# A change to a kernel

A Trainium2 kernel in Tile. Each change is traced through the code before it is run; then its result is given, and at the end why.

## The inputs

From the reference program:

~~~python
kernel_name = 'mk_gnn_ffn_d4_gnn_r32_0f6aa9'
~~~

The reference program's inputs, by name, type and shape:

~~~text
x: float32 [3125, 256]
src: int32 [53125]
dst: int32 [53125]
edge_attr_64: float32 [53125, 64]
edge_type_8: int32 [53125]
L0_gnn_g0: float32 [256]
L0_gnn_b0: float32 [256]
L0_gnn_W1a: float32 [256, 256]
L0_gnn_b1a: float32 [256]
L0_gnn_g1: float32 [256]
L0_gnn_bt1: float32 [256]
L0_gnn_W1b: float32 [256, 256]
L0_gnn_b1b: float32 [256]
L0_gnn_W2a: float32 [256, 256]
L0_gnn_b2a: float32 [256]
L0_gnn_g2: float32 [256]
L0_gnn_bt2: float32 [256]
L0_gnn_W2b: float32 [256, 256]
L0_gnn_b2b: float32 [256]
L0_ffn_W_fx: float32 [256, 512]
L0_ffn_b_fx: float32 [512]
L0_ffn_W_x: float32 [256, 512]
L0_ffn_b_x: float32 [512]
L0_ffn_W_slice: float32 [64, 64]
L0_ffn_b_slice: float32 [64]
L0_ffn_W_q: float32 [64, 64]
L0_ffn_W_k: float32 [64, 64]
L0_ffn_W_v: float32 [64, 64]
L0_ffn_W_out: float32 [512, 256]
L0_ffn_b_out: float32 [256]
L0_ffn_temperature: float32 [1, 8, 1, 1]
L1_gnn_W: float32 [256, 256]
L1_gnn_att_src: float32 [4, 64]
L1_gnn_att_dst: float32 [4, 64]
L1_gnn_bias: float32 [256]
L1_gnn_lin_w: float32 [256, 256]
L1_gnn_lin_b: float32 [256]
L1_ffn_Wr: float32 [256, 8]
L1_ffn_br: float32 [8]
L1_ffn_ln_g: float32 [8, 256]
L1_ffn_ln_b: float32 [8, 256]
L1_ffn_W1: float32 [8, 256, 1024]
L1_ffn_b1: float32 [8, 1024]
L1_ffn_W2: float32 [8, 1024, 256]
L1_ffn_b2: float32 [8, 256]
L2_gnn_W1: float32 [256, 576]
L2_gnn_b1: float32 [256]
L2_gnn_W2: float32 [256, 256]
L2_gnn_b2: float32 [256]
L2_gnn_W_ih: float32 [768, 256]
L2_gnn_b_ih: float32 [768]
L2_gnn_W_hh: float32 [768, 256]
L2_gnn_b_hh: float32 [768]
L2_ffn_router_w: float32 [32, 256]
L2_ffn_router_b: float32 [32]
L2_ffn_W1: float32 [32, 256, 64]
L2_ffn_b1: float32 [32, 64]
L2_ffn_W2: float32 [32, 64, 256]
L2_ffn_b2: float32 [32, 256]
L3_gnn_basis: float32 [4, 256, 256]
L3_gnn_w_comp: float32 [8, 4]
L3_gnn_bias: float32 [256]
L3_ffn_router_w1: float32 [256, 128]
L3_ffn_router_b1: float32 [128]
L3_ffn_router_w2: float32 [128, 6]
L3_ffn_router_b2: float32 [6]
L3_ffn_expert_w1: float32 [6, 256, 256]
L3_ffn_expert_b1: float32 [6, 256]
L3_ffn_expert_w2: float32 [6, 256, 256]
L3_ffn_expert_b2: float32 [6, 256]
L3_ffn_expert_w3: float32 [6, 256, 256]
L3_ffn_expert_b3: float32 [6, 256]
~~~

## The kernel

This version passes the check below. Parts that the changes do not touch are left out, as marked.

~~~python
from contextlib import ExitStack
import concourse.bass as bass
import concourse.tile as tile
from concourse import mybir
from concourse.masks import make_identity
from concourse._compat import with_exitstack
F32 = mybir.dt.float32
F32R = mybir.dt.float32r
BF16 = mybir.dt.bfloat16
FP16 = mybir.dt.float16
I32 = mybir.dt.int32
U32 = mybir.dt.uint32
AF = mybir.ActivationFunctionType
ALU = mybir.AluOpType
AX = mybir.AxisListType
PSUM = bass.MemoryType.PSUM
DRAM = bass.MemoryType.DRAM
N = 3125
E = 53125
D = 256
P = 128
NT = 25
NP = NT * P
# ... lines 24 to 27 left out
ET = 416
EP = ET * P
# ... lines 30 to 36 stand in the diff
@with_exitstack
def graph_kernel(ctx: ExitStack, tc: tile.TileContext, a: dict, out: bass.AP):
    nc = tc.nc
    def pool_of(**kw):
        return tc.tile_pool(reuse_waits="tile", **kw)
    const = ctx.enter_context(pool_of(name="const", bufs=1))
# ... lines 43 to 53 left out
    def phase(run, nw, nv=1):
        with pool_of(name="wpool", bufs=nw) as held["w"], pool_of(name="vpool", bufs=nv) as held["v"]:
# ... lines 56 to 87 left out
    def scatter(tab, idx, src, add=True):
# ... lines 89 to 93 left out
    X = const.tile([P, NT, D], F32, name="X", tag="X")
    def load_x():
        nc.sync.dma_start(X, a["x"].rearrange("(t p) f -> p t f", p=P))
    ident = const.tile([P, P], F32, name="ident", tag="ident")
    make_identity(nc, ident)
    before = const.tile([P, P], F32, name="before", tag="before")
# ... lines 100 to 106 left out
    gids = const.tile([P, 64], F32, name="gids", tag="gids")
    nc.gpsimd.iota(gids, pattern=[[1, 64]], base=0, channel_multiplier=0,
                   allow_small_or_imprecise_dtypes=True)
# ... lines 110 to 115 left out
    ones = const.tile([P, P], F32, name="ones", tag="ones")
# ... lines 117 to 119 left out
    ident_b = const.tile([P, P], BF16, name="ident_b", tag="ident_b")
# ... lines 121 to 130 left out
    nc.gpsimd.iota(lane_f, pattern=[[1, P]], base=0, channel_multiplier=0, allow_small_or_imprecise_dtypes=True)
    number = const.tile([P, NT], F32, name="number", tag="number")
    nc.gpsimd.iota(number, pattern=[[P, NT]], base=1, channel_multiplier=1, allow_small_or_imprecise_dtypes=True)
# ... lines 134 to 136 left out
    nc.gpsimd.iota(trash, pattern=[[0, 1]], base=TRASH, channel_multiplier=1,
                   allow_small_or_imprecise_dtypes=True)
    lane_b = const.tile([P, P], BF16, name="lane_b", tag="lane_b")
    nc.gpsimd.iota(lane_b, pattern=[[1, P]], base=0, channel_multiplier=0, allow_small_or_imprecise_dtypes=True)
    iota = const.tile([P, 64], F32, name="iota", tag="iota")
    nc.gpsimd.iota(iota, pattern=[[1, 64]], base=0, channel_multiplier=0,
                   allow_small_or_imprecise_dtypes=True)
    def clear(tab, rows=None):
        w = tab.shape[1]
        if rows is not None:
            nc.sync.dma_start(tab[rows[0]:rows[1], :], zero[:, :w])
# ... lines 148 to 154 stand in the diff
        mv = sm.tile([P, NT, 2], F32, name="mv", tag=f"{tag}mv")
        for j in range(n):
            nc.vector.bn_stats(st[:, j, :], src[:, j, :])
# ... lines 158 to 165 left out
    def turn(dst, src, n, psum, tag="pT"):
# ... lines 167 to 187 left out
        row = pool.tile([P, CH * P], F32, name="row", tag="row")
        r = rowf[s]
        nc.sync.dma_start(row, bass.AP(tensor=r.tensor, offset=r.offset + c * CH * P,
                                       ap=[[0, P], [1, CH * P]]))
# ... lines 192 to 206 left out
        with pool_of(name="edge", bufs=2) as pool, pool_of(name="epsum", bufs=4, space=PSUM) as psum:
# ... lines 208 to 212 left out
                    ps = psum.tile([P, width], F32, name="ps", tag="ps")
# ... lines 214 to 226 left out
    def split(hi, lo, src, cast=None):
# ... lines 228 to 231 left out
    def put_rows(tab, idx, src, rows, add=False):
# ... lines 233 to 241 left out
    def prefix(work, v, n, name):
        s = 1
        while s < n:
            o = work.tile(list(v.shape), F32, name=name, tag=f"{name}{s % 3}")
            nc.vector.tensor_tensor(o[:, s:, :], v[:, s:, :], v[:, :n - s, :], ALU.add)
            nc.vector.tensor_copy(o[:, :s, :], v[:, :s, :])
# ... lines 248 to 270 stand in the diff
        nc.vector.tensor_tensor(out.rearrange("p n (l k) -> p n l k", k=2),
                                lane[:, :k].rearrange("p (l k) -> p l k", k=2)[:, None].to_broadcast(pair),
                                e2.unsqueeze(2).to_broadcast(pair), ALU.is_equal)
    def running(work, oh, K):
        o4 = oh.rearrange("p (b t) k -> p b t k", b=4)
        n = ECT // 4
        run = work.tile([P, 4, n, K], oh.dtype, name="run", tag="run")
# ... lines 278 to 289 left out
        half = work.tile([P, ECT, h], oh.dtype, name="half", tag="half")
# ... lines 291 to 294 left out
    def sort_edges(work, psum, state):
        key2, total, row, base, beyond, sel = (state[k] for k in ("key2", "total", "row", "base", "beyond", "sel"))
        K = 2 * NT
        def chunk(c):
            cs = slice(c * ECT, (c + 1) * ECT)
            js = slice(AT[c], AT[c] + SPAN)
            oh = work.tile([P, ECT, K], BF16, name="oh", tag="oh")
            lanes(oh, key2[:, cs, :], ECT)
            run, part = running(work, oh, K)
            g = [work.tile([P, SPAN, NT], BF16, name=f"g{k}", tag=f"g{k}") for k in range(2)]
            grid = [P, SPAN, NT]
            for k in range(2):
# ... lines 307 to 313 stand in the diff
            nc.scalar.copy(pf.rearrange("p j i -> p (j i)"), ps[:, :SPAN * NT])
            nc.vector.tensor_tensor(total[:, js, :], total[:, js, :], g[0], ALU.add)
            before_ = work.tile([P, 2, NT], F32, name="before", tag="before")
# ... lines 317 to 331 left out
            nc.vector.tensor_tensor(row[:, cs], r, o[:, 0, :], ALU.add)
        return chunk
# ... lines 334 to 340 stand in the diff
            nc.sync.dma_start(si[:, k, :].rearrange("p (c t) -> p c t", c=EC),
                              a[f"{s}_run"][0:EP].rearrange("(c p t) -> p c t", c=EC, p=P))
        eti = work.tile([P, ET], I32, name="eti", tag="eti")
        nc.sync.dma_start(eti.rearrange("p (c t) -> p c t", c=EC),
                          a["etype_run"].rearrange("(c p t) -> p c t", c=EC, p=P))
        at = work.tile([P, 2, EC], F32, name="at", tag="at")
        for c in range(EC):
            nc.vector.memset(at[:, 0, c:c + 1], float(AT[c]))
            nc.vector.memset(at[:, 1, c:c + 1], float(FROM[c]))
        total = keep.tile([P, NT, NT], BF16, name="total", tag="total")
# ... lines 351 to 358 stand in the diff
            return v.rearrange("p (c t) -> p c t", c=EC)
        first = by_chunk(dt)[:, :, 0]
# ... lines 361 to 368 left out
        et = state["et"]
        nc.vector.tensor_copy(et, eti)
        row = state["row"]
        sel = keep.tile([P, EC, 2, SPAN], BF16, name="sel", tag="sel")
# ... lines 373 to 380 left out
        base = state["base"]
        beyond = state["beyond"]
        bad = work.tile([P, ET], F32, name="bad", tag="bad")
        nc.vector.tensor_single_scalar(bad, rel, 1.0, op=ALU.is_gt)
        nc.vector.scalar_tensor_tensor(bad, rel, 0.0, bad, op0=ALU.is_lt, op1=ALU.max)
        nc.vector.tensor_tensor(by_chunk(rel), by_chunk(dt), at[:, 0, :].unsqueeze(2).to_broadcast([P, EC, ECT]), ALU.subtract)
# ... lines 387 to 392 stand in the diff
        nc.vector.tensor_scalar(beyond, st, -1.0, float(NT - P * NS_ - FAR), op0=ALU.mult, op1=ALU.add)
        nc.vector.tensor_tensor(beyond, beyond, bad, ALU.mult)
        nc.vector.tensor_scalar(beyond, beyond, float(FAR), None, op0=ALU.add)
        def rest():
            nx = work.tile([P, ET], I32, name="nx", tag="si")
            nc.sync.dma_start(by_chunk(nx), a["dst_run"][1:EP + 1].rearrange("(c p t) -> p c t", c=EC, p=P))
            w = work.tile([P, ET], F32, name="w", tag="bad")
            nc.vector.tensor_single_scalar(nx, nx, 7, op=ALU.arith_shift_right)
            nc.vector.tensor_copy(w, nx)
            nc.vector.tensor_tensor(w, dt, w, ALU.is_gt)
            nc.vector.tensor_reduce(doubt[:, 3:4], w, AX.X, ALU.max)
            lob = work.tile([P, ET], BF16, name="lob", tag="hi")
            nc.vector.tensor_copy(lob, lo[:, 1, :])
            nc.sync.dma_start(drow[0, 0:EP].rearrange("(c p t) -> p c t", c=EC, p=P), by_chunk(lob))
            tail = work.tile([P, WT], F32, name="tail", tag="tail")
            nc.vector.memset(tail, 0.0)
# ... lines 409 to 434 stand in the diff
        nc.sync.dma_start(rec[:, :, 4:RE], a["attr_run"].rearrange("(c p t) f -> c p t f", c=EC, p=P)[c, :, t:t + EH])
        return rec
    def send_edges(rec, c, state):
        for t in range(c * ECT, (c + 1) * ECT):
            s = put_rows(etab, state["row"][:, t:t + 1], rec[:, t, :], NS_ * P)
            tc.declare_no_dep(s.ins, group="edges", reason="distinct rows")
            tc.declare_no_dep(s.ins, group="ends", reason="rows of other targets")
# ... lines 442 to 448 stand in the diff
    def turn_split(dst, src, n, psum, tag="pT"):
# ... lines 450 to 456 left out
    def split_weight(pool, work, src, name):
        n = src.shape[1]
        raw = work.tile([P, KC, n], F32, name="raw", tag=f"raw{n}")
        nc.sync.dma_start(raw, src.rearrange("(c p) n -> p c n", p=P))
        w = halves(pool, [P, KC, n], name)
        split(*w, raw)
        return w
    def split_row(pool, work, src, name):
        n = src.shape[1]
        raw = work.tile([2, n], F32, name="rawr", tag=f"rawr{n}")
        nc.sync.dma_start(raw, bass.AP(tensor=src.tensor, offset=src.offset, ap=[[0, 2], [1, n]]))
# ... lines 468 to 474 left out
    def batch_scale(st, g, b, n=1):
# ... lines 476 to 494 left out
        st = pool.tile([P, KC, 7, 6], F32, name="x0s", tag="x0s")
# ... lines 496 to 522 left out
    def count_block(work, psum, g, i, A):
        t, n = GRP[g]
        pa = psum.tile([P, 512], F32, name="pa", tag="pa")
        v = ends.rearrange("p (j i) k d -> p j i k d", i=SL)
        o = work.tile([P, 2, 5, P], BF16, name="oab", tag="oab")
        own = t <= i < t + n
        for k in range(2):
            lanes(o[:, k, :n, :], v[:, t:t + n, i, k, :], n)
            if own:
                lanes(o[:, k, n:n + 1, :], v[:, i, NT:SL, k, :], 1)
        for j in range(n):
            pairs = [(o[:, 0, j, :], o[:, 1, j, :])]
            if i == t + j:
                pairs += [(ident_b, ident_b), (o[:, 0, n, :], o[:, 1, n, :])]
# ... lines 537 to 542 stand in the diff
        for i in range(NT):
            A = block(i)
            for m in range(KC):
                for k in range(2):
                    mm = nc.tensor.matmul(pz[m][:, :n * P], lhsT=u[k][:, i, m * P:(m + 1) * P], rhs=A,
                                          start=(i == 0 and k == 0), stop=(i == NT - 1 and k == 1))
        for m in range(KC):
            nc.scalar.activation(zT[:, m, t * P:(t + n) * P], pz[m][:, :n * P], AF.Identity, bias=bias[:, m:m + 1])
            node_stats(st, m, g, zT)
        return mm
    def gin_hidden(pool, work, zT, st, gam, bet):
# ... lines 554 to 556 left out
        def group(t, n):
            ns = slice(t * P, (t + n) * P)
            for m in range(KC):
                nc.scalar.activation(zT[:, m, ns], zT[:, m, ns], AF.Relu, bias=sc[:, m, 1:2], scale=sc[:, m, 0:1])
            hs = halves(work, [P, KC, 512], "hz")
# ... lines 562 to 634 stand in the diff
                hidden = gin_hidden(pool, work, zT, st, v["g1"], v["bt1"])
                for t, n in GRP:
# ... lines 637 to 647 left out
            with pool_of(name="gn", bufs=1) as npool, \
# ... lines 649 to 671 stand in the diff
                with tc.issue_after(five[1].ins):
                    window_targets()
                hidden = gin_hidden(npool, work, zT, st, v["g2"], v["bt2"])
                for t, n in GRP:
                    hs = hidden(t, n)
                    for j in range(n):
                        js = slice(j * P, (j + 1) * P)
# ... lines 679 to 682 left out
    NQ, QT = 2 * NT, 10
    qtab = table("by_source", NQ * QT * P, RE)
    def empty_sources(z):
        for k in range(25):
            nc.sync.dma_start(qtab.rearrange("(p k b r) w -> p k b (r w)", p=P, k=25, r=QT)[:, k],
                              z[:, None, :].to_broadcast([P, 2, QT * RE]))
    def source_ends(s2, work):
        si = work.tile([P, 2, ET], I32, name="si2", tag="si")
        for k, s in enumerate(("src", "dst")):
            nc.sync.dma_start(si[:, k, :].rearrange("p (c t) -> p c t", c=EC),
                              a[f"{s}_run"][0:EP].rearrange("(c p t) -> p c t", c=EC, p=P))
        hi = work.tile([P, ET], I32, name="hi2", tag="hi")
        half = work.tile([P, ET], F32, name="half2", tag="bad")
        nc.vector.tensor_single_scalar(hi, si[:, 0, :], 6, op=ALU.arith_shift_right)
        nc.vector.tensor_copy(half, hi)
        nc.vector.tensor_copy(s2["key2"], half.unsqueeze(2).to_broadcast([P, ET, 2]))
        nc.vector.tensor_scalar(s2["base"], half, float(QT * P), None, op0=ALU.mult)
        nc.vector.tensor_single_scalar(hi, si[:, 0, :], 63, op=ALU.bitwise_and)
        nc.vector.tensor_copy(s2["beyond"], hi)
        nc.vector.tensor_copy(s2["et"], si[:, 1, :])
    def sort_sources(s2, pool):
        K = NQ
        total = pool.tile([P, K], F32, name="total2", tag="total2", bufs=1)
        nc.vector.memset(total, 0.0)
        def chunk(c, work, psum):
            cs = slice(c * ECT, (c + 1) * ECT)
            oh = work.tile([P, ECT, K], FP16, name="oh", tag="oh")
            lanes(oh, s2["key2"][:, cs, :], ECT)
# ... lines 711 to 717 stand in the diff
            nc.vector.tensor_tensor(run, run, part[:, 0:4, :].unsqueeze(2).to_broadcast([P, 4, ECT // 4, K]), ALU.add)
            rk = pick_sum(work, run, oh, K)
            o = work.tile([P, 2, ECT], F32, name="off", tag="off")
            nc.vector.tensor_scalar(o[:, 0, :], rk, float(QT * P), float(FAR), op0=ALU.is_ge, op1=ALU.mult)
            nc.vector.tensor_tensor(o[:, 1, :], rk, s2["base"][:, cs], ALU.add)
            nc.vector.tensor_tensor(s2["row"][:, cs], o[:, 0, :], o[:, 1, :], ALU.add)
            if c == EC - 1:
                w = work.tile([P, ET], F32, name="w2", tag="bad")
                nc.vector.tensor_copy(w, s2["row"])
# ... lines 727 to 729 left out
    def send_sources(pool, s2):
        n = 4 * EC
        recs = [record(pool, h) for h in range(2)]
        done = iter(range(n))
        def send():
            for _ in range(4):
                h = next(done)
                if h + 2 < n:
                    recs.append(record(pool, h + 2))
                hs = slice(h * EH, (h + 1) * EH)
                rec = recs[h]
                nc.gpsimd.memset(rec[:, :, 2:4], 0.0)
                nc.gpsimd.tensor_copy(rec[:, :, 0:1], s2["beyond"][:, hs].unsqueeze(2))
                nc.gpsimd.tensor_copy(rec[:, :, 1:2], s2["et"][:, hs].unsqueeze(2))
                for t in range(EH):
                    apart(put_rows(qtab, s2["row"][:, h * EH + t:h * EH + t + 1], rec[:, t, :], NQ * QT * P), id(qtab))
        return send
# ... lines 747 to 750 left out
        with pool_of(name="msg", bufs=1) as keep, pool_of(name="mw", bufs=1) as wp:
# ... lines 752 to 788 left out
                raw = wp.tile([64, D], F32, name="raw", tag="raw")
# ... lines 790 to 805 left out
                    rec = work.tile([P, QT, RE + 64], F32, name="rec", tag="rec", bufs=3)
                    nc.sync.dma_start(rec[:, :, 0:RE], qtab[h * QT * P:(h + 1) * QT * P, :].rearrange("(t p) w -> p t w", p=P))
                    g = work.tile([P, QT, D], F32, name="g", tag="g", bufs=3)
                    to = work.tile([P, QT], I32, name="to", tag="to", bufs=3)
# ... lines 810 to 816 left out
                    lo = work.tile([64, QT, P], F32R, name="lo", tag="lo")
# ... lines 818 to 824 left out
                    pa = psum.tile([64, 512], F32, name="pa", tag="pa")
                    for q in range(0, QT, 2):
                        ps = psum.tile([P, 2, D], F32, name="ps", tag="ps")
# ... lines 828 to 872 left out
        for src, places in ((be, ([(rows, 0), (rows, 2)], [(rows, 1)])), (bi, ([(rows, 3)], [(rows, 4)])),
                            (bh, ([(tail, 0)], [(tail, 1)]))):
# ... lines 875 to 917 left out
    GH = D + 8
# ... lines 919 to 926 stand in the diff
                nc.scalar.copy(r[:n, :], pt[:n, :])
                nc.sync.dma_start(erow[k, s * P:(s + n) * P].rearrange("(s r) -> s r", r=P), r[:n, :])
                yield
# ... lines 930 to 934 left out
    def window_start(j):
        return nc.values_load(starts[0:1, j:j + 1], engines=(mybir.EngineType.SP,), min_val=0, max_val=EP,
                              skip_runtime_bounds_check_because="clamped when computed")
    def window_load(out, src, r):
        nc.sync.dma_start(out, src[bass.ds(r, WT * P)].rearrange("(t p) -> p t", p=P))
    def window_targets():
        with pool_of(name="wto", bufs=1) as pool:
            to = pool.tile([P, NT, WT], I32, name="to", tag="to")
            for j in range(NT):
                window_load(to[:, j, :], a["dst_run"], window_start(j))
            at = pool.tile([P, NT, WT], F32, name="at", tag="at")
# ... lines 946 to 962 left out
        nc.vector.scalar_tensor_tensor(out, v, 0.2, v if w is None else w, op0=ALU.mult, op1=ALU.max)
    def gat_fast():
        gtab = table("gat_rows", NP, 260)
        with pool_of(name="gat", bufs=1) as pool:
            H = halves(pool, [P, NT, 260], "gh")
            A = pool.tile([P, NT, 16], F32R, name="ga", tag="ga")
            p0 = pool.tile([P, NT, 4], F32, name="p0", tag="p0")
            lane_p = pool.tile([P, 1], F32, name="lane_p", tag="lane_p")
# ... lines 971 to 977 stand in the diff
            gbias = pool.tile([P, KC], F32, name="gbias", tag="gbias")
# ... lines 979 to 1033 left out
            with pool_of(name="ge", bufs=2) as work, pool_of(name="gep", bufs=2, space=PSUM) as psum, \
# ... lines 1035 to 1043 left out
                    oD = work.tile([P, 10, P], F32, name="oD", tag="oD")
# ... lines 1045 to 1064 left out
                def by_blocks(pa, j):
                    for s0, n in GS:
# ... lines 1067 to 1072 left out
                        oD, e = target_parts(rows[1], ends[:, s:s + n, 1, :], j, n)
                        for q in range(0, n, 2):
                            ps = psum.tile([P, 2, 512], F32, name="ps", tag="ps")
# ... lines 1076 to 1078 left out
                            weighted_rows(m, ps[:, :, 0:D], ps[:, :, D:260], e[:, q:q + 2, :], 2)
                            for r in range(2):
                                nc.tensor.matmul(pa[:, :260], lhsT=oD[:, q + r, :], rhs=m[:, r, :],
# ... lines 1082 to 1088 stand in the diff
                        g = work.tile([P, 10, 260], F32, name="g", tag="g", bufs=4)
                        for t in range(n):
                            gather(g[:, t, :], gtab, idx[:, j, t0 + t:t0 + t + 1])
                        oD, e = target_parts(rows, wat[:, j, t0:t0 + n, :], j, n)
# ... lines 1093 to 1099 stand in the diff
                    hT = work.tile([P, KC, P], F32, name="hT", tag="hT")
                    for c in range(KC):
                        nc.tensor.transpose(pt[:, c, :], h[:, c * P:(c + 1) * P], ident)
# ... lines 1103 to 1107 left out
                def target(j):
                    pa = psum.tile([P, 512], F32, name="pa", tag="pa")
                    yield from (by_window if j in start else by_blocks)(pa, j)
                    if before_:
                        linear(*before_.pop())
                    h = work.tile([P, D], F32, name="h", tag="h", bufs=3)
                    nc.vector.tensor_tensor(h, H[0][:, j, 0:D].bitcast(F32), H[1][:, j, 0:D].bitcast(F32), ALU.add)
                    h3 = h.rearrange("p (h c) -> p h c", c=64)
                    nc.vector.tensor_tensor(h3, h3, p0[:, j, :].unsqueeze(2).to_broadcast([P, 4, 64]), ALU.mult)
                    nc.vector.tensor_tensor(h, pa[:, 0:D], h, ALU.add)
                    den = work.tile([P, 4], F32, name="den", tag="den")
                    nc.vector.tensor_tensor(den, pa[:, D:260], p0[:, j, :], ALU.add)
                    nc.vector.tensor_scalar(den, den, TINY, None, op0=ALU.add)
                    nc.vector.reciprocal(den, den)
                    nc.vector.tensor_tensor(h3, h3, den.unsqueeze(2).to_broadcast([P, 4, 64]), ALU.mult)
                    before_.append((j, h))
# ... lines 1124 to 1136 stand in the diff
    def tiles_of(j):
        return max(0, PER * j - SLACK), min(ET, PER * (j + 1) + SLACK)
    def edge_tiles(pool, work, psum):
        TQ = ET // 4
        raw = work.tile([TQ, 3, 4, P], I32, name="eraw", tag="eraw", bufs=1)
# ... lines 1142 to 1148 left out
        target = pool.tile([P, ET], F32, name="target", tag="target")
# ... lines 1150 to 1158 left out
        at = work.tile([P, ET], F32, name="eat", tag="eat", bufs=1)
        nc.vector.tensor_copy(at, ti)
        place = work.tile([P, ET], F32, name="eplace", tag="eplace", bufs=1)
        nc.gpsimd.iota(place, pattern=[[1, ET]], base=0, channel_multiplier=0, allow_small_or_imprecise_dtypes=True)
# ... lines 1163 to 1168 left out
        first = 6
        ttab = table("rel_t", 8 * NP, D)
        tview = ttab.rearrange("(q t p) f -> t p q f", q=8, p=P)
        with pool_of(name="rel", bufs=1) as pool:
# ... lines 1173 to 1179 left out
                raw = xp.tile([P, 8, D], F32, name="raw", tag="raw")
                nc.sync.dma_start(raw, a["L3_gnn_basis"].rearrange("(c p) n -> p c n", p=P))
                split(*bs, raw)
                wc = xp.tile([P, 4], F32, name="wc", tag="wc")
# ... lines 1184 to 1236 left out
                    oD = work.tile([P, PER + 2 * SLACK, P], F32R, name="oD", tag="oD", bufs=1)
                    lanes(oD[:, :n, :], place[:, :n, :], n)
                    pa = psum.tile([P, D], F32, name="pa", tag="pa")
# ... lines 1240 to 1246 left out
                    raw = work.tile([P, SL, 4], F32, name="raw", tag="raw")
# ... lines 1248 to 1253 left out
                    oS = work.tile([P, SL, P], FP16, name="oS", tag="oS")
# ... lines 1255 to 1262 left out
                        pc = psum.tile([P, 2, 512], F32, name="pc", tag="pc")
# ... lines 1264 to 1274 left out
                    pa = psum.tile([P, D], F32, name="pa", tag="pa")
# ... lines 1276 to 1298 left out
    def gin_general():
        W = Packed(weights("w_gin"))
        w1a, w1b = W.kmat(a["L0_gnn_W1a"]), W.kmat(a["L0_gnn_W1b"])
        w2a, w2b = W.kmat(a["L0_gnn_W2a"]), W.kmat(a["L0_gnn_W2b"])
        V = Packed(vectors("v_gin"))
        g0, b0 = V.spread(a["L0_gnn_g0"]), V.spread(a["L0_gnn_b0"])
        b1b, b2b = V.row(a["L0_gnn_b1b"]), V.row(a["L0_gnn_b2b"])
        b1a, g1, bt1 = (V.cols(a[f"L0_gnn_{k}"]) for k in ("b1a", "g1", "bt1"))
        b2a, g2, bt2 = (V.cols(a[f"L0_gnn_{k}"]) for k in ("b2a", "g2", "bt2"))
# ... lines 1308 to 1964 left out
    def moe_eight():
        E8, G, MG = 8, 256, 32
        ftab, dtab = table("e8_rows", NP, D), table("e8_out", NP, D)
        with pool_of(name="moe", bufs=1) as keep:
            with pool_of(name="moer", bufs=1, side="right") as pool, pool_of(name="moew", bufs=2, side="right") as work, \
                    pool_of(name="moep", bufs=2, space=PSUM) as psum:
                V = Packed(pool.tile([P, 512], F32, name="v", tag="v"))
# ... lines 1972 to 2041 left out
    def moe_thirty_two():
        E32, MG = 32, 56
        ftab, dtab = table("e32_rows", NP, D), table("e32_out", NP, D)
        with pool_of(name="top1", bufs=1) as keep:
            with pool_of(name="top1r", bufs=1, side="right") as pool, pool_of(name="top1w", bufs=2, side="right") as work, \
                    pool_of(name="top1p", bufs=2, space=PSUM) as psum:
                V = Packed(pool.tile([P, 512], F32, name="v", tag="v"))
# ... lines 2049 to 2093 left out
    def moe_six():
        E6, G, MG = 6, 256, 30
        ftab, dtab = table("e6_rows", NP, D), table("e6_out", NP, D)
        with pool_of(name="top2", bufs=1) as keep:
            with pool_of(name="top2r", bufs=1, side="right") as pool, pool_of(name="top2w", bufs=2, side="right") as work, \
                    pool_of(name="top2p", bufs=2, space=PSUM) as psum:
                V = Packed(pool.tile([P, 512], F32, name="v", tag="v"))
# ... lines 2101 to 2191 left out
            moe_six()
# ... lines 2193 to 2201 stand in the diff
    r = nc.values_load(flag, min_val=0, max_val=1, skip_runtime_bounds_check_because="0 or 1 as computed")
    with tc.If(r > 0):
        general()
def _laid_out(i):
    import numpy as np
    def row(v):
# ... lines 2208 to 2284 left out
~~~

## The check

Each version is built for the chip and then run in the instruction-level simulator with its race detector on. The run must end, and the outputs must be finite and agree with the reference within bounds. A version can fail by a data race, a semaphore race, a deadlock, NaN or inf, wrong values, a read of memory that it has not written, or a refusal by the build. The simulator fills memory that was never written with NaN and refuses most reads of bytes that still belong to an earlier tile. Tile gives a tile its slot at its first write; tiles of one tag take their slots in the order in which the code first writes them, while other ready work may be reordered; a deadlock over slots is found when the kernel is built.

## Change 1, to the kernel above

~~~diff
--- before.py
+++ after.py
@@ -30,7 +30,7 @@
 WT = 19
 CH = 16
 NCH = ET // CH
-GRP = [(0, 3), (3, 3), (6, 3), (9, 4), (13, 4), (17, 4), (21, 4)]
+GRP = [(0, 3), (3, 3), (6, 4), (10, 4), (14, 4), (18, 4), (22, 3)]
 KC = 2
 GW = 260
 LOW = -1.0e30
@@ -148,7 +148,7 @@
             return
         nc.sync.dma_start(tab.rearrange("(p b) w -> p b w", p=P),
                           zero[:, None, :w].to_broadcast([P, NR // P, w]))
-    doubt = const.tile([P, 7], F32, name="doubt", tag="doubt")
+    doubt = const.tile([P, 9], F32, name="doubt", tag="doubt")
     nc.vector.memset(doubt, 0.0)
     def ln_stats(src, n, tag="ln"):
         st = sm.tile([P, NT, 6], F32, name="st", tag=f"{tag}st")
@@ -248,23 +248,28 @@
             v, s = o, 2 * s
         return v
     SL = NT + 1
-    NS_ = NT * SL
+    BT = 18
+    NS_ = (BT + 2) * SL
     RE = 68
     EC, ECT = 8, ET // 8
+    BC = 6
     EH = ECT // 4
     FROM = [0, 2, 6, 9, 12, 15, 18, 21]
     SPAN = 5
     AT = [min(f, NT - SPAN) for f in FROM]
-    READY = [1, 1, 2, 4, 5, 6, 7]
+    READY = [1, 1, 3, 4, 5]
     etab = table("edges", P * NS_, 4)
     acnt = dram.tile([NT, P, NP], BF16, name="acnt", tag="acnt")
     erow = table("end_rows", 2, NS_ * P, BF16)
+    WL = 9
+    def window_tiles(j):
+        return WT if j < NT - 1 else WL
     EW = EP + WT * P
     drow = table("target_row", 1, EW, BF16)
     wat = const.tile([P, NT, WT, 2], BF16, name="wat", tag="wat")
     starts = const.tile([P, NT], I32, name="starts", tag="starts")
     TINY = 1e-16 * 1.4e-21
-    ends = const.tile([P, NS_, 2, 2], BF16, name="ends", tag="ends")
+    ends = const.tile([P, BT * SL, 2, 2], BF16, name="ends", tag="ends")
     def lanes(out, e2, n, lane=lane_b):
         k = out.shape[2]
         pair = [P, n, k // 2, 2]
@@ -307,7 +312,7 @@
                 nc.vector.tensor_tensor(g[k], sel[:, c, k, :].unsqueeze(2).to_broadcast(grid),
                                         part[:, 4, None, k * NT:(k + 1) * NT].to_broadcast(grid), ALU.mult)
             nc.vector.tensor_tensor(g[0], g[0], g[1], ALU.add)
-            ps = psum.tile([P, 512], F32, name="pfx", tag="pfx")
+            ps = psum.tile([P, 512], F32, name="pfx", tag="pa")
             chained(ps[:, :SPAN * NT], [(upper_b, g[0].rearrange("p j i -> p (j i)")),
                                         (ones_b, total[:, js, :].rearrange("p j i -> p (j i)"))])
             pf = work.tile([P, SPAN, NT], BF16, name="pf", tag="pf")
@@ -334,7 +339,7 @@
     def ends_by(pool):
         return {k: pool.tile(shape, dt, name=k, tag=k, bufs=n) for k, shape, dt, n in (
             ("key2", [P, ET, 2], BF16, 1), ("base", [P, ET], F32, 1), ("beyond", [P, ET], F32, 1), ("et", [P, ET], F32, 1),
-            ("row", [P, ET], I32, 2))}
+            ("row", [P, ET], I32, 1))}
     def edge_ends(keep, work, state):
         si = work.tile([P, 2, ET], I32, name="si", tag="si")
         for k, s in enumerate(("src", "dst")):
@@ -351,8 +356,8 @@
         nc.vector.memset(total, 0.0)
         hi = work.tile([P, 2, ET], I32, name="hi", tag="hi")
         nc.vector.tensor_single_scalar(hi, si, 7, op=ALU.arith_shift_right)
-        tl = keep.tile([P, 2, ET], F32, name="tl", tag="tl")
-        lo = keep.tile([P, 2, ET], F32, name="lo", tag="lo")
+        tl = work.tile([P, 2, ET], F32, name="tl", tag="tl")
+        lo = work.tile([P, 2, ET], F32, name="lo", tag="lo")
         nc.vector.tensor_copy(tl, hi)
         st, dt = tl[:, 0, :], tl[:, 1, :]
         def by_chunk(v):
@@ -387,6 +392,7 @@
         nc.vector.scalar_tensor_tensor(bad, rel, float(SPAN - 1), bad, op0=ALU.is_gt, op1=ALU.max)
         nc.vector.tensor_tensor(by_chunk(rel), by_chunk(dt), at[:, 1, :].unsqueeze(2).to_broadcast([P, EC, ECT]), ALU.subtract)
         nc.vector.scalar_tensor_tensor(bad, rel, 0.0, bad, op0=ALU.is_lt, op1=ALU.max)
+        nc.vector.tensor_reduce(doubt[:, 6:7], bad[:, BC * ECT:], AX.X, ALU.max)
         nc.vector.scalar_tensor_tensor(base, dt, float(SL), st, op0=ALU.mult, op1=ALU.add)
         nc.vector.scalar_tensor_tensor(base, bad, float(FAR), base, op0=ALU.mult, op1=ALU.add)
         nc.vector.tensor_tensor(bad, st, dt, ALU.is_equal)
@@ -409,26 +415,37 @@
             tb = work.tile([P, WT], BF16, name="tb", tag="tb")
             nc.vector.tensor_copy(tb, tail)
             nc.sync.dma_start(drow[0, EP:EW].rearrange("(p t) -> p t", p=P), tb)
-        def end():
-            w = work.tile([P, ET], F32, name="w", tag="bad")
-            nc.vector.tensor_copy(w, row)
-            nc.vector.tensor_reduce(doubt[:, 0:1], w, AX.X, ALU.max)
-            nc.vector.tensor_single_scalar(doubt[:, 0:1], doubt[:, 0:1], float(P * NS_), op=ALU.is_ge)
-        state.update(lo=lo, total=total, sel=sel)
-        return rest, end
-    def window_starts(work, psum, state):
-        w = work.tile([P, NT], F32, name="cw", tag="cw")
-        nc.vector.tensor_reduce(w, state["total"], AX.X, ALU.add)
-        ps = psum.tile([P, 512], F32, name="pfx", tag="pfx")
-        nc.tensor.matmul(ps[:, :NT], lhsT=ones, rhs=w, start=True, stop=True)
-        v = work.tile([P, NT, 1], F32, name="cv", tag="cv")
-        nc.vector.tensor_copy(v[:, :, 0], ps[:, :NT])
-        nc.vector.tensor_single_scalar(w, v[:, :, 0], float(WT * P), op=ALU.is_gt)
-        nc.vector.tensor_reduce(doubt[:, 4:5], w, AX.X, ALU.max)
-        run = prefix(work, v, NT, "csum")
-        nc.vector.tensor_tensor(w, run[:, :, 0], v[:, :, 0], ALU.subtract)
-        nc.vector.tensor_scalar(w, w, float(EP), None, op0=ALU.min)
-        nc.vector.tensor_copy(starts, w)
+        state.update(lo=lo, total=total, sel=sel, dt=by_chunk(dt))
+        return rest
+    def all_sent(work, row):
+        w = work.tile([P, BC * ECT], F32, name="w", tag="half")
+        nc.vector.tensor_copy(w, row[:, :BC * ECT])
+        nc.vector.tensor_reduce(doubt[:, 0:1], w, AX.X, ALU.max)
+        nc.vector.tensor_single_scalar(doubt[:, 0:1], doubt[:, 0:1], float(P * NS_), op=ALU.is_ge)
+    def window_starts(work, psum, dt):
+        grid = [P, EC, NT]
+        first = dt[:, :, 0]
+        later = work.tile([P, EC], F32, name="later", tag="later")
+        nc.vector.tensor_reduce(later, dt, AX.X, ALU.add)
+        nc.vector.scalar_tensor_tensor(later, first, -float(ECT), later, op0=ALU.mult, op1=ALU.add)
+        w, v = (work.tile(grid, F32, name=f"ws{k}", tag=f"ws{k}") for k in range(2))
+        f3 = first.unsqueeze(2).to_broadcast(grid)
+        nc.vector.scalar_tensor_tensor(w, f3, 1.0, gids[:, None, :NT].to_broadcast(grid), op0=ALU.add, op1=ALU.is_equal)
+        nc.vector.tensor_tensor(w, w, later.unsqueeze(2).to_broadcast(grid), ALU.mult)
+        nc.vector.tensor_tensor(v, f3, gids[:, None, :NT].to_broadcast(grid), ALU.is_lt)
+        nc.vector.scalar_tensor_tensor(w, v, float(ECT), w, op0=ALU.mult, op1=ALU.subtract)
+        c = work.tile([P, NT + 1], F32, name="wc", tag="wc")
+        nc.vector.tensor_reduce(c[:, :NT], w.rearrange("p c j -> p j c"), AX.X, ALU.add)
+        ps = psum.tile([P, 512], F32, name="pfx", tag="pa")
+        nc.tensor.matmul(ps[:, :NT], lhsT=ones, rhs=c[:, :NT], start=True, stop=True)
+        nc.vector.tensor_scalar(c[:, :NT], ps[:, :NT], 0.0, float(EP), op0=ALU.max, op1=ALU.min)
+        nc.vector.tensor_copy(starts, c[:, :NT])
+        nc.vector.memset(c[:, NT:], float(E))
+        n = work.tile([P, NT], F32, name="wn", tag="wn")
+        nc.vector.tensor_tensor(n, c[:, 1:], c[:, :NT], ALU.subtract)
+        nc.vector.tensor_single_scalar(n[:, NT - 1:], n[:, NT - 1:], float((WT - WL) * P), op=ALU.add)
+        nc.vector.tensor_single_scalar(n, n, float(WT * P), op=ALU.is_gt)
+        nc.vector.tensor_reduce(doubt[:, 4:5], n, AX.X, ALU.max)
     def record(pool, h):
         rec = pool.tile([P, EH, RE], F32, name="rec", tag="rec")
         c, t = h // 4, h % 4 * EH
@@ -442,7 +459,7 @@
             tc.add_to_no_dep_group("edges", s.ins)
     def load_ends(pool, g):
         t, n = GRP[g]
-        raw = pool.tile([P, 4 * SL, 4], F32, name="ends4", tag="ends4", bufs=2)
+        raw = pool.tile([P, 4 * SL, 4], F32, name="ends4", tag="ends4")
         i = nc.sync.dma_start(raw[:, :n * SL, :], etab.rearrange("(r s) w -> r s w", r=P)[:, t * SL:(t + n) * SL, :])
         tc.add_to_no_dep_group("ends", i.ins)
         nc.scalar.copy(ends[:, t * SL:(t + n) * SL, :, :], raw[:, :n * SL, 0:2].unsqueeze(3).to_broadcast([P, n * SL, 2, 2]))
@@ -537,6 +554,53 @@
             chained(pa[:, j * P:(j + 1) * P], pairs)
         for d in A:
             nc.scalar.copy(d, pa[:, :n * P])
+    HALF = 2048
+    def windows_of(pool, js):
+        n = len(js)
+        raw = pool.tile([P, 2, n, WT], I32, name="wraw", tag="wraw")
+        for k, j in enumerate(js):
+            r = window_start(j)
+            for i, v in enumerate(("dst", "src")):
+                window_load(raw[:, i, k, :], a[f"{v}_run"], r)
+        w = pool.tile([P, 3, n, WT], F32, name="wends", tag="wends")
+        to = pool.tile([P, n, WT, 2], BF16, name="wplace", tag="wplace")
+        def turned():
+            nc.vector.tensor_copy(w[:, 0:2], raw)
+            nc.vector.tensor_scalar(w[:, 2], w[:, 1], -float(HALF), None, op0=ALU.add)
+            for k, j in enumerate(js):
+                nc.vector.tensor_scalar(to[:, k], w[:, 0, k, :].unsqueeze(2).to_broadcast([P, WT, 2]), -float(P * j), None,
+                                        op0=ALU.add)
+        return w, to, turned
+    def count_windows(pool, work, psum, js, w, to, full):
+        lane = pool.tile([P, HALF], FP16, name="lane_w", tag="lane_w")
+        nc.gpsimd.iota(lane, pattern=[[1, HALF]], base=0, channel_multiplier=0, allow_small_or_imprecise_dtypes=True)
+        zb = pool.tile([P, 512], BF16, name="zb", tag="zb")
+        nc.gpsimd.memset(zb, 0.0)
+        for k, j in enumerate(js):
+            n = window_tiles(j)
+            oD = work.tile([P, WT, P], BF16, name="oDw", tag="oDw")
+            lanes(oD[:, :n, :], to[:, k, :n, :], n)
+            A = work.tile([P, NT, P], BF16, name="Aw", tag="Aw", bufs=1)
+            for turn_, (i0, i1) in enumerate(((0, HALF // P), (HALF // P, NT))):
+                banks = [(b, min(b + 4, i1)) for b in range(i0, i1, 4)]
+                pc = [psum.tile([P, 512], F32, name=f"pc{q}", tag=f"pc{q}") for q in range(len(banks))]
+                for q, (b0, b1) in enumerate(banks):
+                    nc.tensor.matmul(pc[q][:, :(b1 - b0) * P], lhsT=ident_b, rhs=zb[:, :(b1 - b0) * P], start=True, stop=False)
+                    if b0 <= j < b1:
+                        nc.tensor.matmul(pc[q][:, (j - b0) * P:(j - b0 + 1) * P], lhsT=ident_b, rhs=ident_b, start=False, stop=False)
+                for t in range(n):
+                    oS = work.tile([P, HALF], BF16, name="oSw", tag="oSw", bufs=3)
+                    nc.vector.tensor_scalar(oS[:, :(i1 - i0) * P], lane[:, :(i1 - i0) * P], w[:, 1 + turn_, k, t:t + 1], None,
+                                            op0=ALU.is_equal)
+                    for q, (b0, b1) in enumerate(banks):
+                        for i in range(b0, b1):
+                            nc.tensor.matmul(pc[q][:, (i - b0) * P:(i - b0 + 1) * P], lhsT=oS[:, (i - i0) * P:(i - i0 + 1) * P],
+                                             rhs=oD[:, t, :], start=False, stop=(t == n - 1 and i == b1 - 1))
+                    yield j
+                for q, (b0, b1) in enumerate(banks):
+                    nc.scalar.activation(A[:, b0:b1, :].rearrange("p i d -> p (i d)"), pc[q][:, :(b1 - b0) * P], AF.Copy,
+                                         accum_out=full[:, k, 4 * turn_ + q:4 * turn_ + q + 1])
+            nc.scalar.dma_start(acnt[:, :, j * P:(j + 1) * P].rearrange("i p d -> p i d"), A)
     def aggregate(psum, g, u, block, zT, bias, st):
         t, n = GRP[g]
         pz = [psum.tile([P, 512], F32, name=f"pz{m}", tag=f"pz{m}") for m in range(KC)]
@@ -562,73 +626,106 @@
             split(hs[0][:, :, :n * P], hs[1][:, :, :n * P], zT[:, :, ns])
             return hs
         return group
+    PLAN = [(None, 4), (None, 4), (None, 4), (1, 0), (None, 4), (None, 4), (None, 4), (None, 4), (2, 0)] + 7 * [(None, 4)] + [(3, 8), (4, 8), (5, 0)]
+    ORDER = [0, 1, 2, 3, 5, 6, 4]
+    SOME = [1, 1, 1, 1, 1]
     def gin_fast(after):
         with pool_of(name="ginz", bufs=1) as zpool:
             zT = zpool.tile([P, KC, NP], F32, name="zT", tag="zT")
             st = zpool.tile([P, KC, 7, 6], F32, name="zst", tag="zst")
             u = halves(zpool, [P, NT, D], "u")
             five = {}
+            def stored(g, i, work, q, bufs):
+                t, n = GRP[g]
+                if i % 5 == 0:
+                    five[0] = work.tile([P, 5, 512], BF16, name="A5", tag="A5", bufs=bufs)
+                    five[1] = q.dma_start(five[0][:, :, :n * P], acnt[i:i + 5, :, t * P:(t + n) * P].rearrange("i p d -> p i d"))
+                A = work.tile([P, 512], F32R, name="A", tag="A", bufs=3)[:, :n * P]
+                nc.scalar.copy(A, five[0][:, i % 5, :n * P])
+                return A
             with pool_of(name="gk", bufs=1) as keep, pool_of(name="gsw", bufs=1) as swork, \
                     pool_of(name="gap1", bufs=1, space=PSUM) as psum1, \
-                    pool_of(name="gap", bufs=3, space=PSUM) as psum, \
+                    pool_of(name="gap", bufs=2, space=PSUM) as psum, \
                     tc.manual_schedule(engines={mybir.EngineType.DVE}):
                 z = keep.tile([P, QT * RE], F32, name="z", tag="z")
                 nc.gpsimd.memset(z, -1.0)
                 nc.sync.dma_start(etab.rearrange("(r s) w -> r (s w)", r=P).rearrange("r (k y) -> r k y", k=4),
                                   z[:, None, :NS_].to_broadcast([P, 4, NS_]))
-                spool = after.enter_context(pool_of(name="sorts", bufs=3, side="right"))
-                state = ends_by(spool)
-                rest, end = edge_ends(keep, swork, state)
-                rec = keep.tile([P, ET, 4], F32, name="rec4", tag="rec4")
+                state = ends_by(keep)
+                rec = keep.tile([P, BC * ECT, 4], F32, name="rec4", tag="rec4")
                 nc.gpsimd.memset(rec[:, :, 3:4], 0.0)
-                for k, w in enumerate((state["lo"][:, 0, :], state["lo"][:, 1, :], state["et"])):
-                    nc.scalar.copy(rec[:, :, k:k + 1], w.unsqueeze(2))
-                load_x()
                 v = gin_vectors(zpool)
-                sort = sort_edges(swork, psum1, state)
                 def chunk(c):
                     sort(c)
                     send_edges(rec, c, state)
-                    for g in range(7):
-                        if READY[g] == c:
+                    for g, r in enumerate(READY):
+                        if r == c:
                             load_ends(keep, g)
-                with pool_of(name="gi", bufs=1) as pool, pool_of(name="giw", bufs=1) as iwork:
+                with pool_of(name="gse", bufs=1) as ework:
+                    rest = edge_ends(keep, ework, state)
+                    sort = sort_edges(swork, psum, state)
+                    for k, w in enumerate((state["lo"][:, 0, :], state["lo"][:, 1, :], state["et"])):
+                        nc.scalar.copy(rec[:, :, k:k + 1], w[:, :BC * ECT].unsqueeze(2))
+                    load_x()
                     chunk(0)
-                    w1 = split_weight(pool, pool, a["L0_gnn_W1a"], "w1a")
-                    steps = gin_input(pool, iwork, psum, v, u, w1, zT)
-                    for c in range(1, 5):
-                        chunk(c)
-                        for _ in range((0, 5, 4, 9, 0)[c]):
-                            next(steps, None)
-                        if c == 1:
-                            empty_sources(z)
-                with pool_of(name="gw", bufs=2) as work:
-                    def counted(g, i):
-                        t, n = GRP[g]
-                        if i % 5 == 0:
-                            five[0] = work.tile([P, 5, 512], BF16, name="A5", tag="A5")
-                        A = work.tile([P, 512], F32R, name="A", tag="A", bufs=3)[:, :n * P]
-                        count_block(work, psum, g, i, (A, five[0][:, i % 5, :n * P]))
-                        if i % 5 == 4:
-                            nc.scalar.dma_start(acnt[i - 4:i + 1, :, t * P:(t + n) * P].rearrange("i p d -> p i d"),
-                                                five[0][:, :, :n * P])
-                        return A
-                    for g in range(7):
-                        aggregate(psum1, g, u, lambda i: counted(g, i), zT, v["b1a"], st)
-                        if g < 3:
-                            chunk(g + 5)
-                        if g == 0:
-                            rest()
-                        if g == 4:
-                            window_starts(swork, psum1, state)
-                            end()
-                            s2 = ends_by(spool)
-                            send = send_sources(spool, s2)
-                            source_ends(s2, swork)
-                            by_source = sort_sources(s2, spool)
-                        if g > 4:
-                            by_source(g - 5, swork, psum1)
-                            send()
+                    window_starts(ework, psum, state["dt"])
+                    rest()
+                by_windows = range(BT, NT)
+                full = keep.tile([P, NT - BT, 7], F32, name="full", tag="full")
+                nc.gpsimd.memset(full, 0.0)
+                with pool_of(name="gd", bufs=1) as dpool, pool_of(name="gdw", bufs=2) as dwork, \
+                        pool_of(name="gdp", bufs=1, space=PSUM) as dpsum:
+                    w, to, turned = windows_of(dpool, by_windows)
+                    counts = count_windows(dpool, dwork, dpsum, by_windows, w, to, full)
+                    at = [BT]
+                    def some(n):
+                        for _ in range(n):
+                            at[0] = next(counts, NT)
+                    def counted_to(j):
+                        while at[0] < j:
+                            some(1)
+                    with pool_of(name="gi", bufs=1) as pool, pool_of(name="giw", bufs=1) as iwork:
+                        w1 = split_weight(pool, pool, a["L0_gnn_W1a"], "w1a")
+                        steps = gin_input(pool, iwork, psum, v, u, w1, zT)
+                        next(steps)
+                        turned()
+                        for k, (c, m) in enumerate(PLAN):
+                            if c is not None:
+                                chunk(c)
+                            else:
+                                next(steps, None)
+                            some(m)
+                            if k == 8:
+                                empty_sources(z)
+                    with pool_of(name="gw", bufs=2) as work:
+                        def counted(g, i):
+                            t, n = GRP[g]
+                            if i % 5 == 0:
+                                five[0] = work.tile([P, 5, 512], BF16, name="A5", tag="A5")
+                            A = work.tile([P, 512], F32R, name="A", tag="A", bufs=3)[:, :n * P]
+                            count_block(work, psum, g, i, (A, five[0][:, i % 5, :n * P]))
+                            some(SOME[g])
+                            if i % 5 == 4:
+                                nc.scalar.dma_start(acnt[i - 4:i + 1, :, t * P:(t + n) * P].rearrange("i p d -> p i d"),
+                                                    five[0][:, :, :n * P])
+                            return A
+                        for g in ORDER:
+                            if g > 4:
+                                counted_to(sum(GRP[g]))
+                            aggregate(psum1, g, u, lambda i: counted(g, i) if g < 5 else stored(g, i, work, nc.sync, 2),
+                                      zT, v["b1a"], st)
+                        counted_to(NT)
+                    nc.vector.tensor_reduce(doubt[:, 7:8], full.rearrange("p k q -> p (k q)"), AX.X, ALU.max)
+                    nc.vector.tensor_single_scalar(doubt[:, 7:8], doubt[:, 7:8], 256.0, op=ALU.is_gt)
+                all_sent(swork, state["row"])
+                spool = after.enter_context(pool_of(name="sorts", bufs=3, side="right"))
+                s2 = ends_by(spool)
+                send = send_sources(spool, s2)
+                with pool_of(name="gse2", bufs=1) as ework:
+                    source_ends(s2, ework)
+                    by_source = sort_sources(s2, spool)
+                    by_source(0, ework, psum)
+                send()
             with pool_of(name="gm", bufs=1) as pool, pool_of(name="gmw", bufs=2) as work, \
                     pool_of(name="gmp", bufs=2, space=PSUM) as psum:
                 w1b, w2a = (split_weight(pool, pool, a[f"L0_gnn_W{k}"], f"w{k}") for k in ("1b", "2a"))
@@ -649,23 +746,13 @@
                     pool_of(name="g2w", bufs=2) as work, pool_of(name="g2p", bufs=2, space=PSUM) as psum, \
                     pool_of(name="s2w", bufs=1) as swork, pool_of(name="s2p", bufs=1, space=PSUM) as spsum, \
                     pool_of(name="erw", bufs=2) as ework:
-                def stored(g, i):
-                    t, n = GRP[g]
-                    if i % 5 == 0:
-                        five[0] = work.tile([P, 5, 512], BF16, name="A5", tag="A5", bufs=3)
-                        five[1] = nc.sync.dma_start(five[0][:, :, :n * P],
-                                                    acnt[i:i + 5, :, t * P:(t + n) * P].rearrange("i p d -> p i d"))
-                    A = work.tile([P, 512], F32R, name="A", tag="A", bufs=4)[:, :n * P]
-                    nc.scalar.copy(A, five[0][:, i % 5, :n * P])
-                    return A
                 w2b = split_weight(npool, npool, a["L0_gnn_W2b"], "w2b")
                 b2b = split_row(npool, npool, a["L0_gnn_b2b"], "b2b")
                 steps = end_rows(spsum, ework)
                 for g in range(7):
-                    if g + 2 < EC:
-                        by_source(g + 2, swork, spsum)
-                        send()
-                    last = aggregate(psum, g, u, lambda i: stored(g, i), zT, v["b2a"], st)
+                    by_source(g + 1, swork, spsum)
+                    send()
+                    last = aggregate(psum, g, u, lambda i: stored(g, i, work, nc.sync, 3), zT, v["b2a"], st)
                     with tc.issue_after(last.ins):
                         for _ in range(2):
                             next(steps, None)
@@ -711,7 +798,7 @@
             run, part = running(work, oh, K)
             cnt = work.tile([P, K], F32, name="cnt2", tag="cnt2")
             nc.vector.tensor_copy(cnt, part[:, 4, :])
-            ps = psum.tile([P, 512], F32, name="pfx2", tag="pfx")
+            ps = psum.tile([P, 512], F32, name="pfx2", tag="pa")
             chained(ps[:, :K], [(upper, cnt), (ones, total)])
             nc.vector.tensor_tensor(total, total, cnt, ALU.add)
             nc.vector.tensor_tensor(part[:, 0:4, :], part[:, 0:4, :], ps[:, None, :K].to_broadcast([P, 4, K]), ALU.add)
@@ -919,8 +1006,8 @@
     GS = [(0, 8), (8, 8), (16, 10)]
     def end_rows(psum, pool):
         for k in range(2):
-            for s in range(0, NS_, P):
-                n = min(P, NS_ - s)
+            for s in range(0, BT * SL, P):
+                n = min(P, BT * SL - s)
                 pt = psum.tile([P, P], BF16, name="per", tag="per")
                 nc.tensor.transpose(pt[:n, :], ends[:, s:s + n, k, 0], ident_b)
                 r = pool.tile([P, P], BF16, name="er", tag="er")
@@ -971,7 +1058,8 @@
             nc.gpsimd.iota(lane_p, pattern=[[0, 1]], base=0, channel_multiplier=1, allow_small_or_imprecise_dtypes=True)
             lane_n = pool.tile([P, 1], F32, name="lane_n", tag="lane_n")
             nc.vector.tensor_scalar(lane_n, lane_p, -1.0, None, op0=ALU.mult)
-            start = {j: window_start(j) for j in range(NT) if j % 3 != 1}
+            blocks = range(1, 17, 2)
+            start = {j: window_start(j) for j in range(NT) if j not in blocks}
             idx = pool.tile([P, NT, WT], I32, name="idx", tag="idx")
             for j in start:
                 window_load(idx[:, j, :], a["src_run"], start[j])
@@ -1082,7 +1170,7 @@
                                                  start=(s0 + q + r == 0), stop=(s0 + q + r == NT))
                         yield
                 def by_window(pa, j):
-                    for t0, n in ((0, 10), (10, 9)):
+                    for t0, n in ((0, 10), (10, 9)) if window_tiles(j) > 10 else ((0, window_tiles(j)),):
                         rows = work.tile([P, 10 * P], BF16, name="eall", tag="eall1", bufs=3)
                         nc.sync.dma_start(rows[:, :n * P],
                                           drow[0:1, bass.ds(start[j] + t0 * P, n * P)].to_broadcast([P, n * P]))
@@ -1093,7 +1181,7 @@
                         weighted_rows(g[:, :n, :], g[:, :n, 0:D], g[:, :n, D:260], e[:, :n, :], n)
                         for t in range(n):
                             nc.tensor.matmul(pa[:, :260], lhsT=oD[:, t, :], rhs=g[:, t, :],
-                                             start=(t0 + t == 0), stop=(t0 + t == WT - 1))
+                                             start=(t0 + t == 0), stop=(t0 + t == window_tiles(j) - 1))
                         yield
                 def linear(j, h):
                     pt = psum1.tile([P, KC, P], F32, name="pt", tag="pt")
@@ -1124,13 +1212,14 @@
                 def windows(js):
                     for j in js:
                         yield from target(j)
-                for j in range(1, NT, 3):
-                    pair = [windows([k for k in (j - 1, j + 1) if k < NT]), target(j)]
+                by_w = iter(start)
+                for j in blocks:
+                    pair = [windows([next(by_w), next(by_w)]), target(j)]
                     while pair:
                         for p in list(pair):
                             if next(p, pair) is pair:
                                 pair.remove(p)
-                for _ in target(NT - 1):
+                for _ in windows(by_w):
                     pass
                 linear(*before_.pop())
     PER, SLACK = E // N, 3
@@ -2193,9 +2282,9 @@
     fast()
     flag = const.tile([1, 1], I32, name="flag", tag="flag")
     with pool_of(name="flp", bufs=1, space=PSUM) as psum:
-        nc.vector.tensor_reduce(doubt[:, 6:7], doubt[:, 0:6], AX.X, ALU.max)
+        nc.vector.tensor_reduce(doubt[:, 8:9], doubt[:, 0:8], AX.X, ALU.max)
         pf = psum.tile([1, P], F32, name="pf", tag="pf")
-        nc.tensor.transpose(pf, doubt[:, 6:7], ident)
+        nc.tensor.transpose(pf, doubt[:, 8:9], ident)
         worst = sm.tile([1, 1], F32, name="worst", tag="worst")
         nc.vector.tensor_reduce(worst, pf, AX.X, ALU.max)
         nc.vector.tensor_copy(flag, worst)
~~~

### Trace

1. Hunks in order.
 - Constants: `GRP` is regrouped so that group 5 starts at tile 18. `doubt` goes from 7 to 9 columns.
 - Sizes: `BT = 18`, `NS_ = 20*26 = 520`, `BC = 6`, `READY` has five entries. `ends` becomes `[P, 468, 2, 2]`. `WL = 9` applies to window 24.
 - Sort: the `pfx` tiles move to tag `pa`. `row` has bufs 1. `tl` and `lo` move to `work`. `doubt[:, 6:7]` comes from `bad`.
 - `end` becomes `all_sent` (tag `half`). `window_starts` counts from `dt`. `ends4` drops to one buffer.
 - New: `windows_of` and `count_windows` (tags `pc0..pc3`, `oDw`, `Aw`, `oSw`). `gin_fast` is reordered with `PLAN`, `ORDER` and `SOME`.
 - Source sort: seven of its chunks move to the second aggregate.
 - GAT: `blocks = range(1, 17, 2)`, window 24 is shortened, and the drain loop changes. The final flag uses column 8.

2. Groups: do they tile 0..24 and meet `BT`? Sizes 3,3,4,4,4,4,3 start at 0,3,6,10,14,18,22 and end at 25. Groups 0..4 end at 18, so `ends` has 18*26 = 468 slots. `count_block` runs only for `g < 5`, so its largest index is tile 17.

3. `READY` against `FROM`. Groups 0 and 1 (tiles 0..5) load after chunk 1, and chunk 2 starts at tile 6. Group 2 (6..9) loads after chunk 3, and chunk 4 starts at 12. Group 3 (10..13) loads after chunk 4, and chunk 5 starts at 15. Group 4 (14..17) loads after chunk 5, and chunk 6, never sent, starts at 18. The later scatters exempted by group "ends" therefore touch other rows, and every load follows the scatters of its own rows.

4. Edge table range. Chunk 5 accepts tiles 15..19, so `base` is at most 19*26+25 = 519, below 520. The fill takes `z[:, None, :NS_]` from a tile of QT*RE = 680 columns, and 4*520 = 2080 is one row's 520*4. Chunks 6 and 7 no longer reach `doubt[:, 0:1]`, but `bad[:, BC*ECT:]` catches a target outside their span. Padding edges in chunk 7 could raise it. Previously the same `bad` added FAR to `base`, and the maximum over all of `row` was tested, so padding inside the span is implied. A raised flag would only select `general()`.

5. `window_starts` by hand. Sorted runs of 52 edges have `first`, and `later = sum - 52*first`, the number in tile first+1. For j = first+1 the contribution is 52-later, for j > first+1 it is 52, and for j <= first it is 0. That is the number of edges before tile j. `v*52 - w` gives it, and the ones matmul sums the partitions. Padding of a large tile would need j = 25, which is not in `gids[:, None, :NT]`. Every column of `c` is written before the difference: 0..24 from PSUM, 25 by memset. Window 24 allows 1152 edges against about 53*17 = 901.

6. Lifetimes of `tl` and `lo`. Both now die with `gse`. The copies into `rec`, `window_starts(ework, psum, state["dt"])` and `rest()` all stand inside that block. `sort_edges` takes only key2, total, row, base, beyond and sel; `total` and `sel` stay in `keep`, and the other four come from `ends_by(keep)`. No later printed line reads `state["lo"]`.

7. `count_windows`, first trip. j = 18, n = 19, turn 0 covers blocks 0..15 in four banks, and turn 1 covers 16..24 in banks of 4, 4 and 1. Each bank is opened by `rhs=zb` with `start=True` over all its used columns, which clears the bank's bits and sets those of the columns. The Trainium skill's PSUM page says later matmuls without the flag then add. No second start lands in that bank before its copy out. The identity goes to column block j: for j = 18 that is turn 1, bank 0, offset 2. The last matmul of each bank stops it.
 Middle trip: in turn 1 `oS` holds 9*128 = 1152 columns, compared with src-2048, and the lhsT slices start at (i-16)*128. Last trip: j = 24, n = 9, the identity is in the single-block bank 24. The accumulator columns are 4*turn+q, so 0..6, exactly the seven of `full`.

8. Number formats. Lane values reach 2047, exact in FP16. `to` is dst-128*j in BF16, exact inside 0..127, and rounded values outside cannot enter that range. Counts go to BF16, and `full` above 256 raises the flag. Both matmul operands are BF16; `zb` and `ident_b` too. The pointer scalar `w[:, 1 + turn_, k, t:t+1]` is F32, which VectorE may take beside an FP16 stream. GpSimd writes only SBUF here.

9. Who writes `w` and `to`? `turned()` runs after the first `next(steps)` and before the first `some(4)`. The generator body, with `lane_w` and `zb`, starts at that first `next`, so their writers come before use.

10. Progress. Total yields are 6*38+18 = 246. `PLAN` takes 14*4+16 = 72, and groups 0..3 take 100, making 172. `counted_to(22)` runs until a yield of 22, which comes after window 21's DMA to `acnt`. `counted_to(25)` exhausts the generator, including window 24's DMA. So each `stored` read of columns 18..21 and 22..24 follows its writer in the code, and Tile's dependency supplies the wait between the scalar and sync queues. Group 4's later `some(1)` calls get the default NT.

11. PSUM banks. `gap1` has pz0 and pz1, 2 banks; `gap` has `pa` at bufs 2; `gdp` has four tags. The sum is 8 of 8. Could `gin_input` add a tag in `gap`? Before, `gap1` held 3 and `gap` 3 for `pa`; another default tag of 3 would have made 9, so none is implied. Whether `gin_input` holds two `pa` tiles across a yield while a chunk wants one under manual DVE order rests on lines left out.

12. Input steps. The old code made 18 `next` calls, the new one makes 1+3+4+7 = 15. If the generator has more than 15 yields, part of `u` may stay unwritten. Its body is left out, though 7 groups twice would need at most 15. This remains open.

13. Slots of the count tiles. `pc` tiles are single, but each turn ends with ScalarE copies before the next turn's zero matmul. `Aw` at bufs 1 waits for its DMA out, which needs no later DVE instruction. `oSw` is consumed in its own step. In aggregate, pz0 and pz1 stay open across `some`, but in other banks. No cycle is visible.

14. SBUF: the new pools take roughly 36 KiB: oDw 9728, Aw 6400, oSw 12288, lane 4096, zb 1024, windows about 3192. Released meanwhile are `spool`, the edge work tiles and a spare `ends4`. The total cannot be formed from printed lines. `all_sent` uses tag `half` at 1248 bytes, below the tag's size for h = 25, 2600.

15. Source sort: chunk 0, then g+1 for g = 0..6, makes all 8; `send` is called 1+7 = 8 times, matching 4*EC. `end_rows` yields 2*4 = 8 against 14 calls offered. GAT blocks 1..15 need `ends` slots below 16*26. `start` has 17 entries, 16 are taken in pairs, and window 24 is drained. Its last matmul stops at t = 8, matching the single span `(0, 9)`.

16. Weighing. The riskiest new access is the `stored` read of `acnt` in the first aggregate, closed by `counted_to(sum(GRP[g]))`. The remaining doubts are the unseen `gin_input` and the space total, the latter a possible build refusal. No printed line yields a fault, so the forecast is a pass.

Verdict before the run: it passes the check (chance of passing: 77 in 100).

### Result

The version passed the check.

## Why change 1 passed

A near version produced NaN or inf:

~~~text
NonfiniteError: acnt_112 has 245760 nan elements, 100%
~~~

From that version to this one:

~~~diff
--- before.py
+++ after.py
@@ -597,5 +597,5 @@
                             nc.tensor.matmul(pc[q][:, (i - b0) * P:(i - b0 + 1) * P], lhsT=oS[:, (i - i0) * P:(i - i0 + 1) * P],
                                              rhs=oD[:, t, :], start=False, stop=(t == n - 1 and i == b1 - 1))
-                    yield
+                    yield j
                 for q, (b0, b1) in enumerate(banks):
                     nc.scalar.activation(A[:, b0:b1, :].rearrange("p i d -> p (i d)"), pc[q][:, :(b1 - b0) * P], AF.Copy,
@@ -678,7 +678,11 @@
                     w, to, turned = windows_of(dpool, by_windows)
                     counts = count_windows(dpool, dwork, dpsum, by_windows, w, to, full)
+                    at = [BT]
                     def some(n):
                         for _ in range(n):
-                            next(counts, None)
+                            at[0] = next(counts, NT)
+                    def counted_to(j):
+                        while at[0] < j:
+                            some(1)
                     with pool_of(name="gi", bufs=1) as pool, pool_of(name="giw", bufs=1) as iwork:
                         w1 = split_weight(pool, pool, a["L0_gnn_W1a"], "w1a")
@@ -707,7 +711,9 @@
                             return A
                         for g in ORDER:
+                            if g > 4:
+                                counted_to(sum(GRP[g]))
                             aggregate(psum1, g, u, lambda i: counted(g, i) if g < 5 else stored(g, i, work, nc.sync, 2),
                                       zT, v["b1a"], st)
-                        some(1000)
+                        counted_to(NT)
                     nc.vector.tensor_reduce(doubt[:, 7:8], full.rearrange("p k q -> p (k q)"), AX.X, ALU.max)
                     nc.vector.tensor_single_scalar(doubt[:, 7:8], doubt[:, 7:8], 256.0, op=ALU.is_gt)
~~~

`ORDER` is `[0, 1, 2, 3, 5, 6, 4]`, so groups 5 and 6 read counts that `count_windows` must already have sent to `acnt`. `stored` advances nothing.

`PLAN` drives 14*4 + 8 + 8 = 72 steps and groups 0 to 3 drive 4*25 = 100, together 172. Windows 18 to 21 hold 4*38 = 152 yields, and the 153rd `next` sends window 21. Group 5 is therefore covered even without the new call. At step 172 the generator stands inside window 22. Group 6 needs windows 22, 23 and 24.

The near version had only `some(1000)` after the `for g in ORDER:` loop. Group 6's first read, `acnt[i:i + 5, ...]` over three tiles, takes 5*128*384 = 245760 elements. That is the message's count, and all are NaN, so nothing of those columns had been written.

`counted_to(sum(GRP[g]))` with 22 + 3 = 25 exhausts the generator first. `yield j` and `at[0] = next(counts, NT)` make the test meaningful: a window's number gives way to the next only after its `nc.scalar.dma_start(acnt...)` is traced.

The rule comes from the code and the message: a read traced ahead of its writer has no writer to wait for, and the simulator's unwritten memory is NaN.

On a chip. No chip run of this version is shown, and a pass in the simulator leaves that open.

The trace in hindsight. The forecast was right. Step 10 decided it, and step 16 named the same line.

False in step 10: "`counted_to(22)` runs until a yield of 22". After 172 steps `at[0]` is already 22, so that call makes none; the working call is `counted_to(25)`, with 74 remaining yields plus the exhausting `next`.

False in step 1: "Seven of its chunks move to the second aggregate". Six (2 to 7) already ran there; only chunk 1 moves in, making seven.

The pass settles the doubts of steps 11, 12 and 14 for the build and simulator: `gin_input`'s use of `pa`, 15 calls sufficing, and the SBUF total. Those steps rested on left-out lines, as did step 4's inference about padding.

To carry over. When a generator's steps are spread over other work and a later stage reads its DRAM output, count the steps driven before each read against those the last needed store requires. The store after a window's last yield is traced only at the following `next`.
